# A change to a kernel

A Trainium2 kernel in Tile. Each change is traced through the code before it is run; then its result is given, and at the end why.

## The inputs

From the reference program:

~~~python
kernel_name = 'mk_adj_resnorm_d2_adj_512_b98d68'
def setup_inputs(seed: int = 0):
    np.random.seed(seed)
    _w = jnp.asarray
    def _rec_inputs():
        import jax
        import jax.numpy as jnp
        _gk = jax.random.key(seed)
        x = -0.0002928 + 1 * jax.random.normal(jax.random.fold_in(_gk, 1), (32, 512, 512), jnp.float32)
        _a = jax.random.bernoulli(jax.random.fold_in(_gk, 2), 0.0625, (512, 512))
        _a = jnp.logical_or(_a, jnp.swapaxes(_a, -1, -2))
        _a = jnp.logical_or(_a, jnp.eye(512, dtype=bool))
        _af = _a.astype(jnp.float32)
        adj = _af
        return x, adj
    x, adj = _rec_inputs()
    def _L0_gnn_setup():
        import jax, jax.numpy as jnp
        import numpy as np
        B, N, D = (4, 2048, 512)
        H, HD = (8, 64)
        key = jax.random.key(seed)
        ks = jax.random.split(key, 6)
        x = jax.random.normal(ks[0], (B, N, D), dtype=jnp.float32)
        adj = (jax.random.uniform(ks[1], (N, N)) < 0.1).astype(jnp.float32)
        adj = jnp.maximum(adj, jnp.eye(N, dtype=jnp.float32))
        s = 0.02
        Wq = jax.random.normal(ks[2], (D, H * HD), dtype=jnp.float32) * s
        Wk = jax.random.normal(ks[3], (D, H * HD), dtype=jnp.float32) * s
        Wv = jax.random.normal(ks[4], (D, H * HD), dtype=jnp.float32) * s
        bq = jnp.zeros((H * HD,), dtype=jnp.float32)
        bk = jnp.zeros((H * HD,), dtype=jnp.float32)
        bv = jnp.zeros((H * HD,), dtype=jnp.float32)
        return {'x': x, 'adj': adj, 'Wq': Wq, 'bq': bq, 'Wk': Wk, 'bk': bk, 'Wv': Wv, 'bv': bv}
    _L0_gnn_all = _L0_gnn_setup()
    _L0_gnn_in = {k: v for k, v in _L0_gnn_all.items() if k in ('Wq', 'bq', 'Wk', 'bk', 'Wv', 'bv', )}
    del _L0_gnn_all
    def _L1_gnn_setup():
        import jax, jax.numpy as jnp
        import numpy as np
        B, N, D, O = (8, 4096, 512, 512)
        key = jax.random.key(seed)
        k1, k2, k3, k4 = jax.random.split(key, 4)
        x = jax.random.normal(k1, (B, N, D), dtype=jnp.float32)
        adj = jax.random.uniform(k2, (N, N), dtype=jnp.float32)
        weight = jax.random.normal(k3, (D, O), dtype=jnp.float32) * 0.02
        bias = jax.random.normal(k4, (O,), dtype=jnp.float32) * 0.02
        return {'x': x, 'adj': adj, 'weight': weight, 'bias': bias}
    _L1_gnn_all = _L1_gnn_setup()
    _L1_gnn_in = {k: v for k, v in _L1_gnn_all.items() if k in ('weight', 'bias', )}
    del _L1_gnn_all
    return {
        "x": x,
        "adj": adj,
        "L0_gnn_Wq": _L0_gnn_in["Wq"],
        "L0_gnn_bq": _L0_gnn_in["bq"],
        "L0_gnn_Wk": _L0_gnn_in["Wk"],
        "L0_gnn_bk": _L0_gnn_in["bk"],
        "L0_gnn_Wv": _L0_gnn_in["Wv"],
        "L0_gnn_bv": _L0_gnn_in["bv"],
        "L1_gnn_weight": _L1_gnn_in["weight"],
        "L1_gnn_bias": _L1_gnn_in["bias"],
    }
~~~

## The kernel

This version passes the check below.

~~~python
from contextlib import ExitStack
import concourse.bass as bass
import concourse.tile as tile
from concourse import mybir
from concourse.masks import make_identity
from concourse._compat import with_exitstack
FP = mybir.dt.float32
FR = mybir.dt.float32r
I32 = mybir.dt.int32
U8 = mybir.dt.uint8
AF = mybir.ActivationFunctionType
ALU = mybir.AluOpType
AX = mybir.AxisListType
EPS = 1e-5
NEG = -1.0e9
P = 128
HD = 64
EPSILON = 2.0 ** -12
SHRINK = 1.0 - 2.0 ** -13
SQ = 32
TURNS = 6
GROUP = 4
BOUND = 1.0e20
def load_row(nc, pool, v, name):
    t = pool.tile([P, v.shape[0]], FP, name=name)
    nc.sync.dma_start(t, bass.AP(tensor=v.tensor, offset=v.offset, ap=[[0, P], [1, v.shape[0]]]))
    return t
def load_col(nc, pool, v, name):
    t = pool.tile([P, v.shape[0] // P], FP, name=name)
    nc.sync.dma_start(t, v.rearrange("(c p) -> p c", p=P))
    return t
def load_weight(pool, w, name, queue):
    t = pool.tile([P, w.shape[0] // P, w.shape[1]], FP, name=name)
    queue.dma_start(t, w.rearrange("(c p) f -> p c f", p=P))
    return t
@with_exitstack
def general_kernel(ctx: ExitStack, tc, x, adj, Wq, bq, Wk, bk, Wv, bv, W1, b1, out):
    nc = tc.nc
    B, N, D = x.shape
    H = Wq.shape[1] // HD
    NB, DB = N // P, D // P
    root = float(HD) ** 0.5
    consts = ctx.enter_context(tc.tile_pool(name="g_consts", bufs=1))
    work = ctx.enter_context(tc.tile_pool(name="g_work", bufs=1))
    psum = ctx.enter_context(tc.tile_pool(name="g_psum", bufs=1, space=bass.MemoryType.PSUM))
    ident = consts.tile([P, P], FP, name="g_ident")
    make_identity(nc, ident)
    eps = consts.tile([P, 1], FP, name="g_eps")
    nc.gpsimd.memset(eps, EPS)
    wq = load_weight(consts, Wq, "g_wq", nc.scalar)
    wk = load_weight(consts, Wk, "g_wk", nc.sync)
    wv = load_weight(consts, Wv, "g_wv", nc.scalar)
    w1 = load_weight(consts, W1, "g_w1", nc.scalar)
    bq_c = load_col(nc, consts, bq, "g_bq")
    bk_c = load_col(nc, consts, bk, "g_bk")
    bv_r = load_row(nc, consts, bv, "g_bv")
    b1_r = load_row(nc, consts, b1, "g_b1")
    adj_s = consts.tile([P, NB, N], FP, name="g_adj")
    nc.sync.dma_start(adj_s, adj.rearrange("(c p) m -> p c m", p=P))
    mask = consts.tile([P, NB, N], FP, name="g_mask")
    nc.vector.tensor_scalar(mask, adj_s, 0.0, NEG * root, op0=ALU.is_equal, op1=ALU.mult)
    def transpose(dst, src):
        for c in range(NB):
            pt = psum.tile([P, NB, P], FP, name="g_pt")
            for m in range(NB):
                nc.tensor.transpose(pt[:, m, :], src[:, c, m * P:(m + 1) * P], ident)
            nc.vector.tensor_copy(dst[:, :, c * P:(c + 1) * P], pt)
    def product(dst, left, right, bias=None, col=None):
        for r in range(NB):
            pm = psum.tile([P, N], FP, name="g_pm")
            for d in range(DB):
                nc.tensor.matmul(pm, left[:, d, r * P:(r + 1) * P], right[:, d, :],
                                 start=(d == 0), stop=(d == DB - 1))
            if bias is not None:
                nc.vector.tensor_add(dst[:, r, :], pm, bias)
            elif col is not None:
                nc.vector.tensor_scalar(dst[:, r, :], pm, col[:, r:r + 1], None, op0=ALU.add)
            else:
                nc.vector.tensor_copy(dst[:, r, :], pm)
    def norm(rows):
        stat = work.tile([P, NB, 2], FP, name="g_stat")
        for c in range(NB):
            st = work.tile([P, nc.vector.BN_STATS_DIM], FP, name="g_bnst")
            nc.vector.bn_stats(st, rows[:, c, :])
            nc.vector.bn_aggr(stat[:, c, :], st)
        rstd = work.tile([P, NB], FP, name="g_rstd")
        nc.scalar.activation(rstd, stat[:, :, 1], AF.Sqrt, bias=eps)
        nc.vector.reciprocal(rstd, rstd)
        for c in range(NB):
            nc.vector.tensor_scalar(rows[:, c, :], rows[:, c, :], stat[:, c, 0:1], rstd[:, c:c + 1],
                                    op0=ALU.subtract, op1=ALU.mult)
    adjT = consts.tile([P, NB, N], FP, name="g_adjT")
    transpose(adjT, adj_s)
    with tc.For_i(0, B, 1) as b:
        rows = work.tile([P, NB, D], FP, name="g_x")
        nc.sync.dma_start(rows, x[bass.ds(b, 1)].rearrange("o (c p) d -> p (o c) d", p=P))
        flip = work.tile([P, NB, N], FP, name="g_flip")
        transpose(flip, rows)
        q = work.tile([P, NB, N], FP, name="g_q")
        k = work.tile([P, NB, N], FP, name="g_k")
        v = work.tile([P, NB, D], FP, name="g_v")
        product(q, wq, flip, col=bq_c)
        product(k, wk, flip, col=bk_c)
        product(v, flip, wv, bias=bv_r)
        for c in range(NB):
            for h in range(H):
                lanes, hp = slice((h % 2) * HD, (h % 2 + 1) * HD), h // 2
                ps = psum.tile([P, N], FP, name="g_ps")
                nc.tensor.matmul(ps, q[lanes, hp, c * P:(c + 1) * P], k[lanes, hp, :], start=True, stop=True)
                neg = work.tile([P, N], FP, name="g_neg")
                nmax = work.tile([P, 1], FP, name="g_nmax")
                total = work.tile([P, 1], FP, name="g_sum")
                nc.vector.tensor_tensor_reduce(neg, ps, mask[:, c, :], scale=-1.0 / root, scalar=3.0e38,
                                               op0=ALU.add, op1=ALU.min, accum_out=nmax)
                e = work.tile([P, 1, N], FP, name="g_e")
                nc.scalar.activation(e[:, 0, :], neg, AF.Exp, bias=nmax, scale=-1.0, accum_out=total)
                pt = psum.tile([P, NB, P], FP, name="g_pt")
                for j in range(NB):
                    nc.tensor.transpose(pt[:, j, :], e[:, 0, j * P:(j + 1) * P], ident)
                et = work.tile([P, NB, P], FP, name="g_et")
                nc.vector.tensor_copy(et, pt)
                po = psum.tile([P, HD], FP, name="g_po")
                for j in range(NB):
                    nc.tensor.matmul(po, et[:, j, :], v[:, j, h * HD:(h + 1) * HD],
                                     start=(j == 0), stop=(j == NB - 1))
                nc.vector.reciprocal(total, total)
                att = work.tile([P, HD], FP, name="g_att")
                nc.vector.tensor_scalar(att, po, total, None, op0=ALU.mult)
                row = rows[:, c, h * HD:(h + 1) * HD]
                nc.vector.tensor_add(row, row, att)
        norm(rows)
        y = work.tile([P, NB, N], FP, name="g_flip")
        product(y, rows, adjT)
        for c in range(NB):
            nc.vector.tensor_add(rows[:, c, :], rows[:, c, :], b1_r)
        z = work.tile([P, NB, D], FP, name="g_v")
        product(z, y, w1)
        nc.vector.tensor_add(rows, rows, z)
        norm(rows)
        nc.sync.dma_start(out[bass.ds(b, 1)].rearrange("o (c p) d -> p (o c) d", p=P), rows)
def gnn_resnorm_kernel(tc, *args):
    nc = tc.nc
    with tc.tile_pool(name="verdict", bufs=1) as keep:
        verdict = keep.tile([1, 1], I32, name="verdict")
        fast_kernel(tc, verdict, *args)
        amiss = nc.values_load(verdict[0:1, 0:1], min_val=0, max_val=1,
                               skip_runtime_bounds_check_because="it is a comparison's result, 0 or 1")
        with tc.If(amiss > 0):
            general_kernel(tc, *args)
HIGH, REST, BOTH = 0, 1, 2
@with_exitstack
def fast_kernel(ctx: ExitStack, tc, verdict, x, adj, Wq, bq, Wk, bk, Wv, bv, W1, b1, out):
    nc = tc.nc
    B, N, D = x.shape
    H = Wq.shape[1] // HD
    HP = H // 2
    NB = N // P
    DB = D // P
    assert N == 512 and D == 512 and H * HD == D and B > 3
    root = float(HD) ** 0.5
    consts = ctx.enter_context(tc.tile_pool(name="consts", bufs=1))
    work = ctx.enter_context(tc.tile_pool(name="work", bufs=2))
    psum = ctx.enter_context(tc.tile_pool(name="psum", bufs=1, space=bass.MemoryType.PSUM))
    passing = ctx.enter_context(tc.tile_pool(name="passing", bufs=2, space=bass.MemoryType.DRAM))
    ctx.enter_context(tc.manual_schedule())
    def bank(*shape):
        return psum.tile([P, *shape], FP, name="bank", tag="bank", bufs=8)
    def plain(t):
        return t.bitcast(FP)
    X, IN = {}, {}
    def rows_tile(b):
        if b == B - 1:
            return work.tile([P, NB, D], FP, name="xlast", tag="wv", bufs=1)
        return work.tile([P, NB, D], FP, name="xs", bufs=2)
    def load(b):
        X[b] = rows_tile(b)
        nc.sync.dma_start(X[b], x[b].rearrange("(c p) d -> p c d", p=P))
    def load_block(b, c):
        IN[b, c] = work.tile([P, D], FP, name="xin", tag="turn", bufs=TURNS)
        (nc.scalar if c % 2 else nc.sync).dma_start(IN[b, c], x[b, c * P:(c + 1) * P, :])
    def load_squares(b, d):
        if b < B:
            IN[b, d] = work.tile([P, N // SQ, SQ], FP, name="xin", tag="turn", bufs=TURNS)
            place_squares(IN[b, d], x[b], d)
    def place_squares(t, rows, d):
        for i in range(P // SQ):
            cols = rows[:, d * P + i * SQ:d * P + (i + 1) * SQ]
            nc.sync.dma_start(t[i * SQ:(i + 1) * SQ, :, :], cols.rearrange("(j r) f -> r j f", r=SQ))
    RAW = {}
    def load_raw(which, w, m):
        if m % 2 == 0:
            RAW[which, m // 2] = work.tile([P, 2, DB, P], FP, name="e", bufs=8)
        nc.sync.dma_start(RAW[which, m // 2][:, m % 2, :, :],
                          w[:, m * P:(m + 1) * P].rearrange("(c p) f -> p c f", p=P))
    def load_halves(which, w, name, bufs):
        for i in range(2):
            RAW[which, i] = work.tile([P, 2, D], FP, name=name, bufs=bufs)
            nc.sync.dma_start(RAW[which, i], w[2 * i * P:2 * (i + 1) * P, :].rearrange("(c p) f -> p c f", p=P))
    load_block(0, 0)
    load_raw("q", Wq, 0)
    for c in range(1, NB):
        load_block(0, c)
    load_raw("k", Wk, 0)
    bq_c = load_col(nc, consts, bq, "bq_c")
    bk_c = load_col(nc, consts, bk, "bk_c")
    for m in range(1, DB):
        load_raw("q", Wq, m)
        load_raw("k", Wk, m)
    adj_s = work.tile([P, NB, N // SQ, SQ], FP, name="xs", bufs=2)
    for c in range(NB):
        place_squares(adj_s[:, c, :, :], adj, c)
    load_halves("v", Wv, "e", 8)
    bv_r = load_row(nc, consts, bv, "bv_r")
    ident = consts.tile([P, P], FP, name="ident")
    make_identity(nc, ident)
    ones = consts.tile([P, 1], FP, name="ones")
    nc.gpsimd.memset(ones, 1.0)
    eps = consts.tile([P, 1], FP, name="eps")
    nc.gpsimd.memset(eps, EPS)
    zero = consts.tile([P, 1], FP, name="zero")
    nc.gpsimd.memset(zero, 0.0)
    watched = consts.tile([P, 2, NB, GROUP], FP, name="watched")
    nc.gpsimd.memset(watched, 0.0)
    adjT = work.tile([P, NB, N], FR, name="adjT", bufs=1)
    inexact = consts.tile([P, NB], FP, name="inexact")
    gap = consts.tile([P, NB, N], U8, name="gap")
    def adjacency(c):
        turned = work.tile([P, N], FP, name="attT")
        nc.vector.transpose(turned, adj_s[:, c, :, :].rearrange("p j f -> p (j f)"))
        nc.scalar.activation(adjT[:, c, :], turned, AF.Copy)
        nc.vector.tensor_scalar(gap[:, c, :], turned, 0.0, None, op0=ALU.is_equal)
    def look_for_low_half(c):
        kept = work.tile([P, N], FR, name="kept", tag="turn", bufs=TURNS)
        squares = adj_s[:, c, :, :].rearrange("p j f -> p (j f)")
        nc.scalar.activation(kept, squares, AF.Copy)
        cut = work.tile([P, N], FP, name="attT")
        nc.vector.tensor_tensor(cut, squares, plain(kept), op=ALU.not_equal)
        nc.vector.tensor_reduce(inexact[:, c:c + 1], cut, axis=AX.X, op=ALU.add)
    XT, QT, KT, V = {}, {}, {}, {}
    PAIRS = GROUP // 2
    def split_high(high, a):
        nc.scalar.activation(high, a, AF.Copy, scale=EPSILON * SHRINK)
    def split_rest(rest, high, a):
        nc.vector.scalar_tensor_tensor(rest, plain(high), -1.0 / EPSILON, a, op0=ALU.mult, op1=ALU.add)
    def split_both(both, high, rest, engine=nc.gpsimd):
        engine.tensor_sub(both, plain(high), plain(rest))
    def split_weight(high, rest, w):
        nc.scalar.activation(high, w, AF.Copy, scale=SHRINK / EPSILON)
        nc.vector.scalar_tensor_tensor(rest, w, 1.0 / EPSILON, plain(high), op0=ALU.mult, op1=ALU.subtract)
    def both_of_weight(both, high, rest):
        nc.vector.scalar_tensor_tensor(both, plain(high), -EPSILON, plain(rest), op0=ALU.mult, op1=ALU.add)
    def both_of_weight_beside(both, rest, w):
        temp = work.tile([P, N], FR, name="temp", tag="turn", bufs=TURNS)
        nc.scalar.activation(temp, w, AF.Copy, scale=SHRINK)
        nc.gpsimd.tensor_sub(both, plain(rest), plain(temp))
    def factors():
        return [work.tile([P, DB, N], FR, name=f"factors{f}", bufs=1) for f in (HIGH, REST, BOTH)]
    def x_transpose(c):
        if c == 0:
            XT[0] = factors()
        pt = bank(DB, P)
        for d in range(DB):
            nc.tensor.transpose(pt[:, d, :], IN[0, c][:, d * P:(d + 1) * P], ident)
        high, rest = (XT[0][f][:, :, c * P:(c + 1) * P] for f in (HIGH, REST))
        split_high(high, pt)
        split_rest(rest, high, pt)
    def x_both(c, engine):
        split_both(*(XT[0][f][:, :, c * P:(c + 1) * P] for f in (BOTH, HIGH, REST)), engine)
    TURN = {}
    def turn_squares(b, d):
        TURN[b, d] = work.tile([P, N], FP, name="turn", bufs=TURNS)
        nc.vector.transpose(TURN[b, d], IN.pop((b, d)).rearrange("p j f -> p (j f)"))
    def split_x(b, d):
        if d == 0:
            XT[b] = factors()
        high, rest, both = (XT[b][f][:, d, :] for f in range(3))
        a = TURN.pop((b, d))
        split_high(high, a)
        split_rest(rest, high, a)
        split_both(both, high, rest)
    def turns(b):
        return [(turn_squares, b, d) for d in range(DB)] if b < B else []
    def splits_of_x(b):
        return [(split_x, b, d) for d in range(DB)] if b < B else []
    SEQUENCE = [(which, m) for m in range(DB) for which in "qk"]
    CHUNK, KEPT = {}, {}
    AHEAD = 3
    MADE = {}
    def chunk():
        return work.tile([P, 3, DB, P], FR, name="stream", bufs=AHEAD)
    def make_chunk(n):
        which, m = SEQUENCE[n]
        if n < DB:
            made = early[:, n, :, :, :]
        elif n < DB + AHEAD:
            made = chunk()
        else:
            made = work.tile([P, 3, DB, P], FR, name="last_chunk", tag="xs", bufs=2)
        MADE[n] = CHUNK[0, which, m] = made
        split_weight(made[:, HIGH, :, :], made[:, REST, :, :], RAW[which, m // 2][:, m % 2, :, :])
    def finish_chunk(n):
        made = MADE[n]
        both_of_weight(made[:, BOTH, :, :], made[:, HIGH, :, :], made[:, REST, :, :])
    def keep_chunk(n):
        which, m = SEQUENCE[n]
        KEPT[which, m] = passing.tile([P, 3, DB, P], FP, name=f"kept_{which}{m}", bufs=1)
        nc.sync.dma_start(KEPT[which, m], plain(MADE.pop(n)))
    def fetch_chunk(n):
        b, (which, m) = n // len(SEQUENCE), SEQUENCE[n % len(SEQUENCE)]
        if b >= B:
            return
        CHUNK[b, which, m] = chunk()
        nc.sync.dma_start(plain(CHUNK[b, which, m]), KEPT[which, m])
    def one_pass(f, pm, left, right):
        for d in range(DB):
            nc.tensor.matmul(pm, left(f, d), right(f, d), start=(f != REST and d == 0),
                             stop=(f != HIGH and d == DB - 1))
    def three_passes(near, far, left, right):
        for f, pm in ((HIGH, near), (REST, near), (BOTH, far)):
            one_pass(f, pm, left, right)
    def finish_projection(b, which, m, near, far):
        bias, store = {"q": (bq_c, QT), "k": (bk_c, KT)}[which]
        t = store[b, m] = work.tile([P, N], FP, name=which, tag=f"{which}{m // PAIRS}", bufs=PAIRS)
        nc.scalar.activation(t, near, AF.Identity, bias=bias[:, m:m + 1], scale=1.0 + EPSILON)
        nc.vector.tensor_add(t, far, t)
    def project(b, which, m):
        n = b * len(SEQUENCE) + SEQUENCE.index((which, m))
        near, far = bank(N), bank(N)
        w, xt = CHUNK.pop((b, which, m)), XT[b]
        three_passes(near, far, lambda f, d: w[:, f, d, :], lambda f, d: xt[f][:, d, :])
        if b > 0:
            fetch_chunk(n + AHEAD)
        finish_projection(b, which, m, near, far)
    def project_first_two():
        ends = []
        xt = XT[0]
        for which, m in SEQUENCE[:2]:
            ends.append((CHUNK[0, which, m], bank(N), bank(N)))
        for fs in ((HIGH, REST), (BOTH,)):
            for w, near, far in ends:
                for f in fs:
                    one_pass(f, far if f == BOTH else near, lambda f, d: w[:, f, d, :], lambda f, d: xt[f][:, d, :])
        return [(finish_projection, 0, which, m, near, far) for (which, m), (w, near, far) in zip(SEQUENCE, ends)]
    def project_values(b, r):
        near, far = bank(N), bank(N)
        xt = XT[b]
        three_passes(near, far, lambda f, d: xt[f][:, d, r * P:(r + 1) * P], lambda f, d: wv[:, f, d, :])
        t = V[b, r] = work.tile([P, N], FP, name="v", bufs=NB)
        nc.vector.scalar_tensor_tensor(t, near, 1.0 + EPSILON, bv_r, op0=ALU.mult, op1=ALU.add)
        nc.vector.tensor_add(t, far, t)
    def projections(b):
        return [(project, b, which, m) for which, m in SEQUENCE] if b < B else []
    def values(b):
        return [(project_values, b, r) for r in range(NB)] if b < B else []
    STAT, RSTD, SHIFT, HIGHS, LOWS = {}, {}, {}, {}, {}
    def statistics(b, which, c):
        if b + which not in STAT:
            STAT[b + which] = work.tile([P, 2 * NB, 2], FP, name="stat", bufs=3)
            RSTD[b + which] = work.tile([P, 2 * NB], FP, name="rstd", bufs=3)
            SHIFT[b + which] = work.tile([P, 2 * NB], FP, name="shift", bufs=3)
        st = work.tile([P, nc.vector.BN_STATS_DIM], FP, name="bnst")
        nc.vector.bn_stats(st, X[b][:, c, :])
        nc.vector.bn_aggr(STAT[b + which][:, which * NB + c, :], st)
    def square_root(t, slots):
        nc.scalar.activation(RSTD[t][:, slots], STAT[t][:, slots, 1], AF.Sqrt, bias=eps)
    def invert_root(t, slots):
        rstd = RSTD[t][:, slots]
        nc.vector.reciprocal(rstd, rstd)
        nc.vector.scalar_tensor_tensor(SHIFT[t][:, slots], STAT[t][:, slots, 0], -1.0, rstd,
                                       op0=ALU.mult, op1=ALU.mult)
    def normalise(t, slot):
        row = X[t - slot // NB][:, slot % NB, :]
        nc.scalar.activation(row, row, AF.Identity, bias=SHIFT[t][:, slot:slot + 1],
                             scale=RSTD[t][:, slot:slot + 1])
    def split(b, d):
        cols = X[b][:, :, d * P:(d + 1) * P]
        room = d // PAIRS if b == B - 2 else 0
        high = work.tile([P, NB, P], FR, name="high", tag=f"q{room}", bufs=PAIRS)
        low = work.tile([P, NB, P], FR, name="low", tag=f"k{room}", bufs=PAIRS)
        HIGHS[b, d], LOWS[b, d] = high, low
        nc.scalar.activation(high, cols, AF.Copy)
        if b == B - 2:
            nc.vector.tensor_sub(low, cols, plain(high))
        else:
            nc.gpsimd.tensor_sub(low, cols, plain(high))
    def store(b, blocks=None):
        for c in blocks or ():
            nc.sync.dma_start(out[b, c * P:(c + 1) * P, :], X[b][:, c, :])
        if blocks is None:
            nc.sync.dma_start(out[b].rearrange("(c p) d -> p c d", p=P), X[b])
    YT = {}
    def split_y(b, d, pm, engine=nc.gpsimd):
        high, rest, both = (YT[b][f][:, d, :] for f in range(3))
        split_high(high, pm)
        split_rest(rest, high, pm)
        split_both(both, high, rest, engine)
    def aggregate(b, d):
        if d == 0:
            YT[b] = factors()
        pm = bank(N)
        parts = [part[:, m, :] for part in (HIGHS.pop((b, d)), LOWS.pop((b, d))) for m in range(NB)]
        for n, part in enumerate(parts):
            nc.tensor.matmul(pm, part, adjT[:, n % NB, :], start=(n == 0), stop=(n == 2 * NB - 1))
        if b < B - 2 and d + PAIRS < DB:
            split(b, d + PAIRS)
        split_y(b, d, pm)
    def split_rows(b, c):
        halves = work.tile([P, 2, D], FR, name="halves", tag="e", bufs=8)
        high, low = halves[:, 0, :], halves[:, 1, :]
        HIGHS[b, c], LOWS[b, c] = high, low
        row = X[b][:, c, :]
        nc.scalar.activation(high, row, AF.Copy)
        nc.vector.tensor_sub(low, row, plain(high))
    def add_bias(b, c):
        nc.gpsimd.tensor_add(X[b][:, c, :], X[b][:, c, :], b1_r)
    def aggregate_rows(b):
        banks = [bank(N) for _ in range(DB)]
        for c in range(NB):
            for d, pm in enumerate(banks):
                for part in (LOWS[b, c], HIGHS[b, c]):
                    nc.tensor.matmul(pm, part[:, d * P:(d + 1) * P], adjT[:, c, :],
                                     start=(c == 0 and part is LOWS[b, c]), stop=(c == NB - 1 and part is HIGHS[b, c]))
        YT[b] = factors()
        for d, pm in enumerate(banks):
            split_y(b, d, pm, nc.gpsimd if d < 2 else nc.vector)
    def convolve(b, r):
        near, far = bank(N), bank(N)
        yt = YT[b]
        three_passes(near, far, lambda f, d: yt[f][:, d, r * P:(r + 1) * P], lambda f, d: w1[:, f, d, :])
        row = X[b][:, r, :]
        nc.vector.scalar_tensor_tensor(row, near, 1.0 + EPSILON, row, op0=ALU.mult, op1=ALU.add)
        nc.vector.tensor_add(row, far, row)
    def aggregation(b):
        return [[(f, b, d) for d in range(DB)] if b >= 0 else [] for f in (split, aggregate)]
    def convolution(b):
        return [(convolve, b, r) for r in range(NB)] if b >= 0 else []
    E, ES, OUT, AT, ROWS, PART, INVERSE, TURNED, PASSED = ({} for _ in range(9))
    def scores(b, g):
        later = []
        for hp in range(g * PAIRS, (g + 1) * PAIRS):
            for j in range(NB):
                e = E[b, hp, j] = work.tile([P, 2, N], FP, name="e", bufs=8)
                ps = [bank(N) for _ in range(2)]
                for s in range(2):
                    lanes = slice(s * HD, (s + 1) * HD)
                    keys, queries = KT[b, hp][lanes, :], QT[b, hp][lanes, :]
                    nc.tensor.matmul(ps[s], keys[:, j * P:(j + 1) * P], queries, start=True, stop=True)
                for s in range(2):
                    nc.vector.scalar_tensor_tensor(e[:, s, :], gap[:, j, :], NEG * root, ps[s],
                                                   op0=ALU.mult, op1=ALU.add)
                nc.scalar.activation(e, e, AF.Exp, scale=1.0 / root)
            added = [(add_exponentials, b, hp, j) for j in range(1, NB)]
            if hp % PAIRS:
                later = added
            else:
                run(added)
        return later
    def add_exponentials(b, hp, j):
        if j == 1:
            ES[b, hp] = work.tile([P, 2, N], FP, name="es", bufs=PAIRS)
        nc.gpsimd.tensor_add(ES[b, hp], ES[b, hp] if j > 1 else E[b, hp, 0], E[b, hp, j])
    def attend(b, hp):
        po = bank(N)
        for j in range(NB):
            e = E.pop((b, hp, j))
            for s in range(2):
                h = 2 * hp + s
                nc.tensor.matmul(po[s * HD:(s + 1) * HD, :], V[b, j][:, h * HD:(h + 1) * HD], e[:, s, :],
                                 start=(j == 0), stop=(j == NB - 1))
        OUT[b, hp] = po
    def turn_out(b, hp):
        po = OUT.pop((b, hp))
        at = AT[b, hp] = work.tile([P, N], FP, name="attT")
        if b == B - 1:
            nc.scalar.activation(at, po, AF.Copy)
            return
        nc.vector.transpose(at, po)
        TURNED[b, hp] = passing.tile([P, N], FP, name="turned")
        nc.sync.dma_start(TURNED[b, hp], at)
    def fetch_rows(b, hp):
        rows = ROWS[b, hp] = work.tile([P, NB, P], FP, name="rows")
        turned = TURNED.pop((b, hp)).rearrange("(i r) (c j f) -> j r c i f", r=SQ, c=NB, f=SQ)
        for j in range(P // SQ):
            nc.sync.dma_start(rows[j * SQ:(j + 1) * SQ, :, :].rearrange("p c (i f) -> p c i f", f=SQ), turned[j])
    def fold_squares(b, hp):
        if hp % PAIRS == 0:
            PART[b, hp // PAIRS] = work.tile([P, P // SQ, NB, GROUP], FP, name="part", bufs=1)
        part = PART[b, hp // PAIRS]
        es = ES.pop((b, hp))
        squares = [work.tile([P, N], FP, name="square", tag="turn", bufs=TURNS) for _ in range(2)]
        for s in range(2):
            nc.vector.transpose(squares[s], es[:, s, :])
        for s in range(2):
            nc.vector.tensor_reduce(part[:, :, :, 2 * (hp % PAIRS) + s].rearrange("p i c -> p c i"),
                                    squares[s].rearrange("p (c i f) -> p c i f", c=NB, f=SQ), axis=AX.X,
                                    op=ALU.add)
        if hp % PAIRS == PAIRS - 1:
            PASSED[b, hp // PAIRS] = passing.tile([P, P // SQ, NB * GROUP], FP, name="passed")
            nc.sync.dma_start(PASSED[b, hp // PAIRS], part.rearrange("p i c h -> p i (c h)"))
    def fetch_parts(b, g):
        part = PART[b, g].rearrange("p a c h -> p a (c h)")
        passed = PASSED.pop((b, g)).rearrange("(a r) i x -> i r a x", r=SQ)
        for i in range(P // SQ):
            nc.sync.dma_start(part[i * SQ:(i + 1) * SQ, :, :], passed[i])
    def add_up(b, g):
        both = work.tile([P, 2, NB, GROUP], FP, name="inverse")
        total, inverse = both[:, 0, :, :], both[:, 1, :, :]
        nc.vector.tensor_reduce(total, PART.pop((b, g)).rearrange("p a c h -> p c h a"), axis=AX.X, op=ALU.add)
        nc.vector.reciprocal(inverse, total)
        nc.gpsimd.tensor_add(watched, watched, both)
        INVERSE[b, g] = inverse
    def inverse_of(b, hp):
        first = 2 * hp % GROUP
        return INVERSE[b, 2 * hp // GROUP][:, :, first:first + 2]
    def scale_rows(b, hp):
        rows, inverse = ROWS[b, hp], inverse_of(b, hp)
        for c in range(NB):
            for s in range(2):
                part = rows[:, c, s * HD:(s + 1) * HD]
                nc.scalar.activation(part, part, AF.Identity, bias=zero, scale=inverse[:, c, s:s + 1])
    def add_rows(b, hp):
        cols = X[b][:, :, hp * P:(hp + 1) * P]
        nc.gpsimd.tensor_add(cols, cols, ROWS.pop((b, hp)))
    def turn_back(b, hp):
        pt = OUT[b, hp] = bank(NB, 2, HD)
        for c in range(NB):
            nc.tensor.transpose(pt[:, c, :, :], AT[b, hp][:, c * P:(c + 1) * P], ident)
    def last_residual(b, hp):
        pt = OUT.pop((b, hp))
        nc.vector.tensor_mul(pt, pt, inverse_of(b, hp)[:, :, :, None].to_broadcast([P, NB, 2, HD]))
        cols = X[b][:, :, hp * P:(hp + 1) * P]
        nc.vector.tensor_add(cols, pt.rearrange("p c s d -> p c (s d)"), cols)
    def judge():
        seen = consts.tile([P, 3], FP, name="seen")
        nc.vector.tensor_reduce(seen[:, 0:2], watched.rearrange("p k c h -> p k (c h)"), axis=AX.X, op=ALU.add)
        nc.vector.tensor_reduce(seen[:, 2:3], inexact, axis=AX.X, op=ALU.add)
        well = consts.tile([P, 4], FP, name="well")
        nc.vector.tensor_scalar(well[:, 0:2], seen[:, 0:2], BOUND, None, op0=ALU.is_le)
        nc.vector.tensor_scalar(well[:, 2:3], seen[:, 2:3], 0.0, None, op0=ALU.is_equal)
        nc.vector.tensor_reduce(well[:, 3:4], well[:, 0:3], axis=AX.X, op=ALU.min)
        return well[:, 3:4]
    def run(units):
        for unit in units:
            unit[0](*unit[1:])
    still = work.tile([P, N], FP, name="attT")[:, 0:P]
    nc.vector.memset(still, 0.0)
    pm = bank(P)
    def stay_warm(times):
        for _ in range(times):
            nc.tensor.matmul(pm, still, still, start=True, stop=True)
    early = work.tile([P, DB, 3, DB, P], FR, name="early", tag="w1", bufs=1)
    stay_warm(7)
    x_transpose(0)
    x_both(0, nc.gpsimd)
    make_chunk(0)
    stay_warm(2)
    for c in range(1, NB):
        x_transpose(c)
        x_both(c, nc.gpsimd if c < NB - 1 else nc.vector)
        stay_warm(1)
    stay_warm(2)
    make_chunk(1)
    finish_chunk(0)
    finish_chunk(1)
    def load_last_weight():
        RAW["w1"] = work.tile([P, DB, D], FP, name="xs", bufs=2)
        nc.sync.dma_start(RAW["w1"], W1.rearrange("(c p) f -> p c f", p=P))
    def split_values_weight(d):
        w = RAW["v", d // 2][:, d % 2, :]
        split_weight(wv[:, HIGH, d, :], wv[:, REST, d, :], w)
        both_of_weight_beside(wv[:, BOTH, d, :], wv[:, REST, d, :], w)
    def split_last_weight(d):
        split_weight(w1[:, HIGH, d, :], w1[:, REST, d, :], RAW["w1"][:, d, :])
        both_of_weight(w1[:, BOTH, d, :], w1[:, HIGH, d, :], w1[:, REST, d, :])
    def norm(t, which):
        if t - which < 0:
            return []
        lo, hi = which * NB, (which + 1) * NB
        return [(square_root, t, slice(lo, hi)), (invert_root, t, slice(lo, hi))] + [
            (normalise, t, slot) for slot in range(lo, hi)]
    def folds(b, g):
        return [(fold_squares, b, hp) for hp in range(g * PAIRS, (g + 1) * PAIRS)]
    def survey(b, which=1):
        return [(statistics, b, which, c) for c in range(NB)] if b >= 0 else []
    def residuals(b, g):
        return [[(f, b, hp) for hp in range(g * PAIRS, (g + 1) * PAIRS)] for f in (scale_rows, add_rows)]
    def biases(b):
        return [(add_bias, b, c) for c in range(NB)] if b >= 0 else []
    def merge(units, behind):
        merged = []
        for k in range(max(len(units), len(behind))):
            merged += units[k:k + 1] + (behind[k] if k < len(behind) else [])
        return merged
    def take_scores(b, g):
        run(scores(b, g))
    def iteration(b):
        units = projections(b + 1)
        scaled, added = residuals(b, 0)
        later_scaled, later_added = residuals(b, 1)
        turned, divided = turns(b + 2), splits_of_x(b + 2)
        splits, gathered = aggregation(b - 1)
        squares = [(load_squares, b + 2, d) for d in range(DB)]
        folded = folds(b, 1)
        attend(b, 0)
        turn_out(b, 0)
        run(survey(b - 2)[NB - 1:])
        attend(b, 1)
        turn_out(b, 1)
        if b > 0:
            fetch_parts(b, 0)
        take_scores(b, 1)
        fetch_rows(b, 0)
        fetch_rows(b, 1)
        if b == 0:
            seen = [(look_for_low_half, c) for c in range(NB)]
            run(merge(units[:4], [[(fold_squares, b, 1), (fetch_parts, b, 0)], seen[:2], seen[2:],
                                  [(add_up, b, 0)] + folded[:1]]))
        else:
            old, young = norm(b - 1, 1), norm(b - 1, 0)
            spare = [(split_last_weight, d) for d in range(DB)] if b == 1 else []
            roots = slice(0, 2 * NB if b > 1 else NB)
            if b == 1:
                run(survey(0, 0))
            run(merge(units[:4], [[(add_up, b, 0)], folded[:1] + [(square_root, b - 1, roots)],
                                  [(invert_root, b - 1, roots)] + old[2:] + spare[:2],
                                  ([(store, b - 2)] if b > 1 else []) + young[2:] + spare[2:]]))
        attend(b, 2)
        run(folded[1:])
        turn_out(b, 2)
        if b == 0:
            load_last_weight()
        load(b)
        attend(b, 3)
        turn_out(b, 3)
        fetch_parts(b, 1)
        run(scaled)
        later = scores(b + 1, 0)
        run(added + later)
        run(merge(units[4:], [[(fetch_rows, b, 2), (fetch_rows, b, 3)], [(add_up, b, 1)], [(fold_squares, b + 1, 0)], []]))
        units = values(b + 1)
        run(merge(units, [splits[:1], splits[1:2] + [(fold_squares, b + 1, 1)] + squares, later_scaled,
                          later_added]))
        if b == B - 2:
            load(B - 1)
        run(merge(gathered, [turned[:1], turned[1:2], turned[2:3], turned[3:] + biases(b - 1)]))
        fresh, seen = survey(b, 0), survey(b - 1)
        if b == B - 2:
            seen = []
        if b > 0:
            run(merge(convolution(b - 1)[:NB if b < B - 2 else NB // 2],
                      [fresh[:2], fresh[2:], seen[:2], seen[2:3]]))
        run(divided)
    def last_halves(b):
        splits, gathered = aggregation(b - 1)
        attend(b, 0)
        turn_out(b, 0)
        attend(b, 1)
        turn_out(b, 1)
        take_scores(b, 1)
        turn_back(b, 0)
        turn_back(b, 1)
        fetch_parts(b, 0)
        run(norm(b - 1, 0) + convolution(b - 2)[NB // 2:] + splits)
        attend(b, 2)
        turn_out(b, 2)
        attend(b, 3)
        turn_out(b, 3)
        turn_back(b, 2)
        turn_back(b, 3)
        run([(add_up, b, 0)] + folds(b, 1) + [(fetch_parts, b, 1), (last_residual, b, 0), (last_residual, b, 1)])
        run(merge(gathered, [[unit] for unit in survey(b - 2)]) + norm(b - 1, 1))
        store(b - 2)
        run([(add_up, b, 1), (last_residual, b, 2), (last_residual, b, 3)])
    units = projections(0)
    ends = project_first_two()
    for n in range(2, 4):
        make_chunk(n)
        finish_chunk(n)
    run(ends)
    adjacency(0)
    wv = work.tile([P, 3, DB, N], FR, name="wv", bufs=1)
    for n in range(2, len(units)):
        if n + 2 < len(units):
            make_chunk(n + 2)
            finish_chunk(n + 2)
        run(units[n:n + 1])
        if n < 5:
            adjacency(n - 1)
        if n > 3:
            split_values_weight(n - 4)
    for n in range(AHEAD):
        keep_chunk(n)
    for d in range(2):
        load_squares(1, d)
    for n in range(AHEAD, len(units)):
        keep_chunk(n)
    for d in range(2, DB):
        load_squares(1, d)
    for n in range(AHEAD):
        fetch_chunk(len(SEQUENCE) + n)
    w1 = work.tile([P, 3, DB, N], FR, name="w1", bufs=1)
    b1_r = load_row(nc, consts, b1, "b1_r")
    take_scores(0, 0)
    run(merge(values(0), [[unit] for unit in turns(1)]))
    run(splits_of_x(1))
    fold_squares(0, 0)
    for b in range(B - 1):
        iteration(b)
    last_halves(B - 1)
    t = B - 1
    rest, final = convolution(t - 1), convolution(t)
    ahead, seen, next_ = norm(t, 0), survey(t - 1), norm(t, 1)
    run(biases(t - 1) + survey(t, 0) + ahead[:2])
    for c in range(NB):
        run(ahead[2 + c:3 + c])
        split_rows(t, c)
        run(rest[c:c + 1] + seen[c:c + 1])
    for c in range(NB):
        add_bias(t, c)
    run(next_[:2])
    aggregate_rows(t)
    run(next_[2:])
    store(t - 1)
    well = judge()
    for table, name, shape in ((STAT, "stat", (2 * NB, 2)), (RSTD, "rstd", (2 * NB,)), (SHIFT, "shift", (2 * NB,))):
        table[t + 1] = work.tile([P, *shape], FP, name=name, bufs=3)
    for r, unit in enumerate(final):
        run([unit])
        statistics(t, 1, r)
        slot = slice(NB + r, NB + r + 1)
        square_root(t + 1, slot)
        invert_root(t + 1, slot)
        if r == NB - 1:
            row = X[t][:, r, :]
            nc.vector.tensor_scalar(row, row, STAT[t + 1][:, NB + r, 0:1], RSTD[t + 1][:, NB + r:NB + r + 1],
                                    op0=ALU.subtract, op1=ALU.mult)
        else:
            normalise(t + 1, NB + r)
        store(t, [r])
        if r == 1:
            pm = bank(N)
            nc.tensor.matmul(pm[0:1, 0:1], well, ones[:, 0:1], start=True, stop=True)
            nc.vector.tensor_scalar(verdict, pm[0:1, 0:1], P - 0.5, None, op0=ALU.is_lt)
_INS = ["x", "adj", "L0_gnn_Wq", "L0_gnn_bq", "L0_gnn_Wk", "L0_gnn_bk", "L0_gnn_Wv", "L0_gnn_bv",
        "L1_gnn_weight", "L1_gnn_bias"]
def kernel(**inputs):
    import numpy as np
    import concourse.bacc as bacc
    from concourse.bass_utils import run_bass_kernel_spmd
    nc = bacc.Bacc("TRN2", target_bir_lowering=False, num_devices=1)
    arrays, args = {}, []
    for name in _INS:
        a = np.ascontiguousarray(inputs[name])
        arrays[f"in_{name}_dram"] = a
        args.append(nc.dram_tensor(f"in_{name}_dram", a.shape, mybir.dt.from_np(a.dtype), kind="ExternalInput").ap())
    shape = arrays["in_x_dram"].shape
    args.append(nc.dram_tensor("out_dram", shape, FP, kind="ExternalOutput").ap())
    with tile.TileContext(nc) as tc:
        gnn_resnorm_kernel(tc, *args)
    r = run_bass_kernel_spmd(nc, [arrays], core_ids=[0])
    return r.results[0]["out_dram"]
~~~

## The check

Each version is built for the chip and then run in the instruction-level simulator with its race detector on. The run must end, and the outputs must be finite and agree with the reference within bounds. A version can fail by a data race, a semaphore race, a deadlock, NaN or inf, wrong values, a read of memory that it has not written, or a refusal by the build. The simulator fills memory that was never written with NaN and refuses most reads of bytes that still belong to an earlier tile. Tile gives a tile its slot at its first write; tiles of one tag take their slots in the order in which the code first writes them, while other ready work may be reordered; a deadlock over slots is found when the kernel is built.

## Change 1, to the kernel above

~~~diff
--- before.py
+++ after.py
@@ -379,10 +379,7 @@
         low = work.tile([P, NB, P], FR, name="low", tag=f"k{room}", bufs=PAIRS)
         HIGHS[b, d], LOWS[b, d] = high, low
         nc.scalar.activation(high, cols, AF.Copy)
-        if b == B - 2:
-            nc.vector.tensor_sub(low, cols, plain(high))
-        else:
-            nc.gpsimd.tensor_sub(low, cols, plain(high))
+        (nc.vector if b == B - 2 or d >= PAIRS else nc.gpsimd).tensor_sub(low, cols, plain(high))
     def store(b, blocks=None):
         for c in blocks or ():
             nc.sync.dma_start(out[b, c * P:(c + 1) * P, :], X[b][:, c, :])
@@ -423,13 +420,23 @@
         YT[b] = factors()
         for d, pm in enumerate(banks):
             split_y(b, d, pm, nc.gpsimd if d < 2 else nc.vector)
+    def finish_row(b, r, near, far):
+        row = X[b][:, r, :]
+        nc.vector.scalar_tensor_tensor(row, near, 1.0 + EPSILON, row, op0=ALU.mult, op1=ALU.add)
+        nc.vector.tensor_add(row, far, row)
     def convolve(b, r):
         near, far = bank(N), bank(N)
         yt = YT[b]
         three_passes(near, far, lambda f, d: yt[f][:, d, r * P:(r + 1) * P], lambda f, d: w1[:, f, d, :])
-        row = X[b][:, r, :]
-        nc.vector.scalar_tensor_tensor(row, near, 1.0 + EPSILON, row, op0=ALU.mult, op1=ALU.add)
-        nc.vector.tensor_add(row, far, row)
+        finish_row(b, r, near, far)
+    def convolve_two(b):
+        ends = [(r, bank(N), bank(N)) for r in range(2)]
+        yt = YT[b]
+        for f in (HIGH, REST, BOTH):
+            for r, near, far in ends:
+                one_pass(f, far if f == BOTH else near, lambda f, d: yt[f][:, d, r * P:(r + 1) * P],
+                         lambda f, d: w1[:, f, d, :])
+        return [(finish_row, b, r, near, far) for r, near, far in ends]
     def aggregation(b):
         return [[(f, b, d) for d in range(DB)] if b >= 0 else [] for f in (split, aggregate)]
     def convolution(b):
@@ -563,14 +570,13 @@
     finish_chunk(0)
     finish_chunk(1)
     def load_last_weight():
-        RAW["w1"] = work.tile([P, DB, D], FP, name="xs", bufs=2)
-        nc.sync.dma_start(RAW["w1"], W1.rearrange("(c p) f -> p c f", p=P))
+        nc.sync.dma_start(plain(w1[:, REST, :, :]), W1.rearrange("(c p) f -> p c f", p=P))
     def split_values_weight(d):
         w = RAW["v", d // 2][:, d % 2, :]
         split_weight(wv[:, HIGH, d, :], wv[:, REST, d, :], w)
         both_of_weight_beside(wv[:, BOTH, d, :], wv[:, REST, d, :], w)
     def split_last_weight(d):
-        split_weight(w1[:, HIGH, d, :], w1[:, REST, d, :], RAW["w1"][:, d, :])
+        split_weight(w1[:, HIGH, d, :], w1[:, REST, d, :], plain(w1[:, REST, d, :]))
         both_of_weight(w1[:, BOTH, d, :], w1[:, HIGH, d, :], w1[:, REST, d, :])
     def norm(t, which):
         if t - which < 0:
@@ -603,7 +609,7 @@
         folded = folds(b, 1)
         attend(b, 0)
         turn_out(b, 0)
-        run(survey(b - 2)[NB - 1:])
+        run(survey(b - 2)[NB // 2:])
         attend(b, 1)
         turn_out(b, 1)
         if b > 0:
@@ -611,64 +617,68 @@
         take_scores(b, 1)
         fetch_rows(b, 0)
         fetch_rows(b, 1)
+        look = []
+        if b < 2:
+            look = [(look_for_low_half, c) for c in range(b * PAIRS, (b + 1) * PAIRS)]
         if b == 0:
-            seen = [(look_for_low_half, c) for c in range(NB)]
-            run(merge(units[:4], [[(fold_squares, b, 1), (fetch_parts, b, 0)], seen[:2], seen[2:],
-                                  [(add_up, b, 0)] + folded[:1]]))
+            run(merge(units[:4], [[(fold_squares, b, 1), (fetch_parts, b, 0)], [], [(add_up, b, 0)], folded[:1]]))
         else:
             old, young = norm(b - 1, 1), norm(b - 1, 0)
-            spare = [(split_last_weight, d) for d in range(DB)] if b == 1 else []
             roots = slice(0, 2 * NB if b > 1 else NB)
             if b == 1:
                 run(survey(0, 0))
             run(merge(units[:4], [[(add_up, b, 0)], folded[:1] + [(square_root, b - 1, roots)],
-                                  [(invert_root, b - 1, roots)] + old[2:] + spare[:2],
-                                  ([(store, b - 2)] if b > 1 else []) + young[2:] + spare[2:]]))
+                                  [(invert_root, b - 1, roots)] + old[2:],
+                                  ([(store, b - 2)] if b > 1 else []) + young[2:]]))
         attend(b, 2)
-        run(folded[1:])
         turn_out(b, 2)
+        run(look)
         if b == 0:
             load_last_weight()
         load(b)
         attend(b, 3)
         turn_out(b, 3)
-        fetch_parts(b, 1)
         run(scaled)
         later = scores(b + 1, 0)
         run(added + later)
-        run(merge(units[4:], [[(fetch_rows, b, 2), (fetch_rows, b, 3)], [(add_up, b, 1)], [(fold_squares, b + 1, 0)], []]))
+        weight = [(split_last_weight, d) for d in range(DB)] if b == 1 else []
+        run(merge(units[4:], [folded[1:] + [(fetch_rows, b, 2), (fetch_rows, b, 3), (fetch_parts, b, 1)], [],
+                              [(fold_squares, b + 1, 0)] + weight[:1], weight[1:2]]))
         units = values(b + 1)
-        run(merge(units, [splits[:1], splits[1:2] + [(fold_squares, b + 1, 1)] + squares, later_scaled,
-                          later_added]))
+        run(merge(units, [splits[:1] + weight[2:3], splits[1:2] + [(add_up, b, 1), (fold_squares, b + 1, 1)] + squares,
+                          weight[3:] + later_scaled, later_added]))
         if b == B - 2:
             load(B - 1)
-        run(merge(gathered, [turned[:1], turned[1:2], turned[2:3], turned[3:] + biases(b - 1)]))
+        shift = biases(b - 1)
+        run(merge(gathered, [turned[:1], turned[1:2] + shift[:1], turned[2:3] + shift[1:2], turned[3:] + shift[2:]]))
         fresh, seen = survey(b, 0), survey(b - 1)
         if b == B - 2:
-            seen = []
-        if b > 0:
-            run(merge(convolution(b - 1)[:NB if b < B - 2 else NB // 2],
-                      [fresh[:2], fresh[2:], seen[:2], seen[2:3]]))
+            run(merge(convolution(b - 1)[:NB // 2], [fresh[:2], fresh[2:]]))
+        elif b > 0:
+            run(merge(convolution(b - 1), [[], fresh[:2], fresh[2:], seen[:2]]))
         run(divided)
     def last_halves(b):
         splits, gathered = aggregation(b - 1)
+        young = norm(b - 1, 0)
         attend(b, 0)
         turn_out(b, 0)
         attend(b, 1)
         turn_out(b, 1)
+        fetch_parts(b, 0)
+        add_up(b, 0)
         take_scores(b, 1)
         turn_back(b, 0)
         turn_back(b, 1)
-        fetch_parts(b, 0)
-        run(norm(b - 1, 0) + convolution(b - 2)[NB // 2:] + splits)
+        run(young[:1] + [(last_residual, b, 0), (last_residual, b, 1)] + young[1:2] + folds(b, 1)[:1])
+        run(convolution(b - 2)[NB // 2:] + young[2:] + splits)
         attend(b, 2)
         turn_out(b, 2)
         attend(b, 3)
         turn_out(b, 3)
         turn_back(b, 2)
         turn_back(b, 3)
-        run([(add_up, b, 0)] + folds(b, 1) + [(fetch_parts, b, 1), (last_residual, b, 0), (last_residual, b, 1)])
-        run(merge(gathered, [[unit] for unit in survey(b - 2)]) + norm(b - 1, 1))
+        run(folds(b, 1)[1:] + [(fetch_parts, b, 1)])
+        run(merge(gathered, [[unit, shift] for unit, shift in zip(survey(b - 2), biases(b - 1))]) + norm(b - 1, 1))
         store(b - 2)
         run([(add_up, b, 1), (last_residual, b, 2), (last_residual, b, 3)])
     units = projections(0)
@@ -700,6 +710,7 @@
         fetch_chunk(len(SEQUENCE) + n)
     w1 = work.tile([P, 3, DB, N], FR, name="w1", bufs=1)
     b1_r = load_row(nc, consts, b1, "b1_r")
+    work.tile([P, NB, D], FP, name="xs", bufs=2)
     take_scores(0, 0)
     run(merge(values(0), [[unit] for unit in turns(1)]))
     run(splits_of_x(1))
@@ -710,21 +721,20 @@
     t = B - 1
     rest, final = convolution(t - 1), convolution(t)
     ahead, seen, next_ = norm(t, 0), survey(t - 1), norm(t, 1)
-    run(biases(t - 1) + survey(t, 0) + ahead[:2])
+    run(survey(t, 0) + ahead[:2])
     for c in range(NB):
-        run(ahead[2 + c:3 + c])
+        run(ahead[2 + c:3 + c] + rest[c:c + 1])
         split_rows(t, c)
-        run(rest[c:c + 1] + seen[c:c + 1])
     for c in range(NB):
         add_bias(t, c)
-    run(next_[:2])
+    run(seen + next_[:2])
     aggregate_rows(t)
     run(next_[2:])
     store(t - 1)
     well = judge()
     for table, name, shape in ((STAT, "stat", (2 * NB, 2)), (RSTD, "rstd", (2 * NB,)), (SHIFT, "shift", (2 * NB,))):
         table[t + 1] = work.tile([P, *shape], FP, name=name, bufs=3)
-    for r, unit in enumerate(final):
+    for r, unit in enumerate(convolve_two(t) + final[2:]):
         run([unit])
         statistics(t, 1, r)
         slot = slice(NB + r, NB + r + 1)
~~~

### Trace

1. The hunks, in order.
 - `split`: `low` is made on vector when `d >= PAIRS`.
 - `finish_row` and `convolve_two`: four PSUM banks for rows 0 and 1.
 - `load_last_weight`: the DMA goes into `w1[:, REST]`, tag "w1", instead of an "xs" tile. `split_last_weight` reads it there.
 - `iteration`:
   - `survey(b - 2)` now runs from `NB // 2`.
   - `look_for_low_half` is divided over b = 0 and 1 (tags "turn", "attT", "xs").
   - `folded[1:]`, `fetch_parts(b, 1)` and `add_up(b, 1)` move later (tags "es", "part", "turn", "inverse").
   - Weight splits and biases move.
 - `last_halves`: `fetch_parts`, `add_up`, residuals, folds and biases move.
 - Prologue: an "xs" tile that is never written.
 - Tail: biases, surveys and residual convolutions are reordered. `convolve_two(t) + final[2:]` replaces `final`.

2. `split`. `low` is FR in SBUF, and `cols` and `plain(high)` are SBUF. `nc.vector.tensor_sub` already has this form for b == B-2. All operands span 128 partitions and start in quadrant 0. Closed.

3. `convolve_two`. The lambdas capture `r`, but `one_pass` consumes them inside the same loop trip. Per row, HIGH starts `near` and REST stops it, and BOTH starts and stops `far`. Each accumulation group has its own bank, so no first matmul clears another group's bits, as the Trainium skill's PSUM page requires. The returned list has 2 units and `final[2:]` has 2, so r runs 0..3. The four banks of `aggregate_rows` are read by `split_y` before `YT` is used. Closed.

4. `w1`. Its tile() call comes before iteration 0, so the name exists when `load_last_weight` runs. The "w1" slot was held by `early`, whose readers, `project_first_two`, `project` and `keep_chunk(0..3)` among them, all precede in code. The DMA shapes are [128,4,512] on both sides with dtype FP. In `split_weight(w1[:, HIGH, d], w1[:, REST, d], plain(w1[:, REST, d]))`, the activation reads the raw weight and writes HIGH. The vector op then computes w/EPSILON - high over w, element on identical element. `both_of_weight` needs only high and rest. The 2x_2P overlap hazard needs a single-source op, and this op has two tensor sources. At b = 1 the four units fall after projections 6 and 7 and values 0 and 2, all before `convolution(0)`. Closed.

5. "xs", bufs=2. Before the first load, `adj_s` and `last_chunk` hold the slots. The unwritten tile takes none, since a slot comes at the first write. `load(0)` takes the place of `last_chunk`, free after `project` and `keep_chunk(7)`. `adj_s` is read by `look` for c = 0,1 in iteration 0 and c = 2,3 in iteration 1, and `run(look)` stands before `load(1)`. `load(2)` follows `store(0)`. `inexact` gets all four columns before `judge`. Closed.

6. "turn", six slots. At `look`, no IN or TURN tile is alive. Two `kept` tiles fit. At the values stage two squares and four IN tiles make six, and each TURN tile follows a released one. Closed.

7. Surveys. Iteration 1 runs `seen[:2]` for X[0], and iteration 2 runs `survey(0)[2:]` before `square_root(1, 0:8)`. Iteration B-2 runs no `seen`, and `last_halves` surveys all four rows of B-3. `convolve` r writes row r before its statistics are read. Closed.

8. Biases. Does a bias reach X[b-1] before its high and low parts are taken? `aggregate(b-1, 1)` issues `split(b-1, 3)`, and `merge` puts `shift[:1]` behind it. In `last_halves` all `splits` precede the biases. The removed `biases(t - 1)` is replaced by the zip there, so each row is added once. Closed.

9. "es", bufs=2. In iteration b, `take_scores(b, 1)` makes ES[b,2] and ES[b,3], and `folded[:1]` reads ES[b,2]. `scores(b + 1, 0)` then writes ES[b+1,0] in that place. `later` writes ES[b+1,1] by gpsimd, but the other slot still holds ES[b,3]. Its reader `fold_squares(b, 3)` now comes after `project(b+1, "q", 2)` in the following merge. Is that a cycle? The gpsimd add waits for vector transposes. Vector reaches them after the projection's add, which needs PE, scalar and XT made earlier, with no later gpsimd work. With per-engine order alone this wait resolves, so gpsimd stalls but does not hang here.

10. "part", `name="part", bufs=1`, untouched by the diff. The tile is made when `hp % PAIRS == 0`. The passing order was `add_up(b, 1)` behind the sixth projection, then `fold_squares(b + 1, 0)` behind the seventh. The new order for b = 0 is:
 - behind units[4]: `fold_squares(0, 3)` completes PART[0,1], then the fetch_rows calls, then `fetch_parts(0, 1)` writes it back;
 - behind units[5]: nothing;
 - behind units[6]: `fold_squares(1, 0)` makes PART[1,0] and its `nc.vector.tensor_reduce(part[...])` is the first write;
 - behind values 0: a split;
 - behind values 1: `add_up(0, 1)`, whose `nc.vector.tensor_reduce(total, PART.pop((b, g))...)` is the last read of PART[0,1].

11. Does anything release PART[0,1] earlier? Its accessors are the folds' reductions, the DMA out to `passed`, the DMAs back, and that last reduction. Only `add_up` pops it, and its `total` has no earlier copy. The one slot is therefore needed by a vector instruction that stands before the vector instruction that frees it. Vector is a strict FIFO queue by the Trainium skill's TensorE page, so in written order the first reduction waits for ever for the second.

12. Can the second be brought forward? It has no data dependence on `fold_squares(1, 0)`, so a scheduler free to reorder ready work could take it first. The kernel enters `tc.manual_schedule()`, whose name and the hand interleaving by `merge` point to written order being kept. The printed lines do not define it. Elsewhere each `add_up` precedes the next pair's first fold: `add_up(b, 0)` stands before `folded[:1]` in both branches, and in `last_halves` it precedes `folds(b, 1)`. The inversion in step 10 is the only one, and it repeats for every b from 0 to B-2.

13. `last_halves`. `fetch_parts(b, 0)` and `add_up(b, 0)` come before `folds(b, 1)[:1]`, so "part" is free there. `last_residual(b, 0)` and `(b, 1)` follow `turn_back` and the inverse. `add_up(b, 1)` precedes the last two residuals. Closed.

14. Weighing. Arithmetic, initialisation and banks hold. The "es" inversion crosses engines and resolves. The "part" inversion lies on one engine with one slot, and is met first in iteration 0. The forecast is a slot deadlock, found when the kernel is built. The doubt is whether the builder may still lift `add_up` over the blocked fold.

Verdict before the run: it deadlocks (chance of passing: 20 in 100).

### Result

The version deadlocked.

~~~text
DeadlockException: Deadlock detected!
Tile part_1020 (needed by I-1025, InstTensorReduce from kernel.py::501) is waiting for a slot of tag 'part' (without tag= or offset=, a tile's tag is its name) of pool 'work' (bufs=1); all of that tag's slots are held by part_805.
Tile bank_1146 (needed by I-1155, InstMatmult from kernel.py::316) is waiting for a slot of tag 'bank' (without tag= or offset=, a tile's tag is its name) of pool 'psum' (bufs=8); all of that tag's slots are held by bank_1028, bank_1046, bank_1047, bank_1063, bank_1064, bank_1112, bank_1113, bank_1145.
If the tiles on a line above must be live at the same time, raise bufs= for their tag or give some of them another tag.
  line 768, in kernel: with tile.TileContext(nc) as tc:
~~~

## Trying a fix

Steps 10 to 12 found it: I-1025, the InstTensorReduce that first writes part_1020, waits on the one "part" slot, held by part_805 until `add_up(b, 1)`. The repair puts that call directly before `(fold_squares, b + 1, 0)`; the bank line likely follows from the stalled vector queue.

~~~diff
--- before.py
+++ after.py
@@ -644,7 +644,7 @@
         weight = [(split_last_weight, d) for d in range(DB)] if b == 1 else []
         run(merge(units[4:], [folded[1:] + [(fetch_rows, b, 2), (fetch_rows, b, 3), (fetch_parts, b, 1)], [],
-                              [(fold_squares, b + 1, 0)] + weight[:1], weight[1:2]]))
+                              [(add_up, b, 1), (fold_squares, b + 1, 0)] + weight[:1], weight[1:2]]))
         units = values(b + 1)
-        run(merge(units, [splits[:1] + weight[2:3], splits[1:2] + [(add_up, b, 1), (fold_squares, b + 1, 1)] + squares,
+        run(merge(units, [splits[:1] + weight[2:3], splits[1:2] + [(fold_squares, b + 1, 1)] + squares,
                           weight[3:] + later_scaled, later_added]))
         if b == B - 2:
~~~

The last read of PART[b, 1] now precedes the first write of PART[b + 1, 0], and `fetch_parts(b, 1)` still precedes that read by two projections. "inverse" keeps its alternation, with the older tile's `scale_rows` calls already issued. No "es" tile appears in the message, which supports step 9. The remaining risk is a fault later than the first deadlock: the moved biases, the "xs" tile never written, or the four banks that `convolve_two` takes at once. Chance of passing: 85 in 100.

The patched version was refused by the build.

~~~text
DOES NOT COMPILE: [INTERNAL_ERROR] [NCC_INLA001] Unhandled exception with message: === BIR verification failed ===
Reason: Instruction output is consumed by FP32r matmult I-1852 but is not rounded to FP32r
Instruction: I-835
Opcode: DMACopy
Instruction Source: (DMACopy: I-835)Source Kernel "kernel:"File "kernel.py",line 573
Output index: 0
Argument AP:
Access Pattern: [[6144,128],[512,4],[1,512]]
Offset: 2048
Memory Location: {w1_431}@SB<0,97312>(128x24576)#Internal DebugInfo: <w1_431||[128, 3, 4, 512]>
[cut]
~~~

### A second try, on top of the first

The slot deadlock is gone, and a build refusal that it hid now shows; step 4 had closed this point. DMACopy I-835 writes w1_431 at offset 2048, which is 4 * 512 and so the start of `REST`. That is the new `load_last_weight`. It puts unrounded W1 into a location read by FP32r matmult I-1852, and the later overwrite by `split_weight` does not satisfy the verifier. The message is cut after the first frames. A repair has to stage W1 in FP tiles outside `w1`. "xs" has two slots, needed by `adj_s`, X[0] and X[1]. "turn" has six: in iteration 1, after `look`, four blocks of W1 leave two for each fold's squares. In iteration 0 the next four `load_squares` tiles would collide with them, so the load moves to b = 1.

~~~diff
--- before.py
+++ after.py
@@ -571,5 +571,7 @@
     finish_chunk(1)
     def load_last_weight():
-        nc.sync.dma_start(plain(w1[:, REST, :, :]), W1.rearrange("(c p) f -> p c f", p=P))
+        for d in range(DB):
+            RAW["w1", d] = work.tile([P, D], FP, name="raw_w1", tag="turn", bufs=TURNS)
+            nc.sync.dma_start(RAW["w1", d], W1[d * P:(d + 1) * P, :])
     def split_values_weight(d):
         w = RAW["v", d // 2][:, d % 2, :]
@@ -577,5 +579,5 @@
         both_of_weight_beside(wv[:, BOTH, d, :], wv[:, REST, d, :], w)
     def split_last_weight(d):
-        split_weight(w1[:, HIGH, d, :], w1[:, REST, d, :], plain(w1[:, REST, d, :]))
+        split_weight(w1[:, HIGH, d, :], w1[:, REST, d, :], RAW["w1", d])
         both_of_weight(w1[:, BOTH, d, :], w1[:, HIGH, d, :], w1[:, REST, d, :])
     def norm(t, which):
@@ -634,5 +636,5 @@
         turn_out(b, 2)
         run(look)
-        if b == 0:
+        if b == 1:
             load_last_weight()
         load(b)
~~~

Every write into `w1` is now an engine output in FR, as in the kernel that passed. Four W1 blocks and two squares make six "turn" tiles. By the `load_squares` calls only block 3 remains; with two squares and four IN tiles that makes seven, but the last IN tile can take a square's slot after its reduction, which stands earlier. No tag grows. The remaining risk is an unseen fault behind this refusal in the moved residuals or the tail. Chance of passing: 84 in 100.

The patched version passed the check.

The run confirms both repairs together: the order of `add_up` and the W1 blocks staged in "turn" pass the check, in the simulator and not on a chip. The patch cures the deadlock and the refusal. It gives up the delay of `add_up(b, 1)` past the last projection of `units[4:]` and the first two value projections, and the W1 load in iteration 0 straight into `w1`. A second "part" slot is another place to mend the deadlock; no run printed here tested it.

## Why change 1 failed

With one slot and the written order kept, the last read of a tile must stand before the next tile's first write when both are on the same in-order queue. The `bufs=1` comes from the code of `fold_squares`, and the in-order VectorE queue from the Trainium skill's TensorE page. Before the change, `[(add_up, b, 1)], [(fold_squares, b + 1, 0)]` kept that order.

The second fault has its own rule, shown by the build's message: a DMA of raw data from a kernel input into a location that an FP32r matmul reads must be rounded to FP32r. A DMA is not refused as such: `fetch_chunk` fills FR chunks by DMA from `KEPT`, a tile of the `passing` pool, and that stands in versions that pass. The verifier refused the DMA of raw W1, although `split_weight` writes the same elements before `convolve` reads them. A separate FP tile for the raw weight protected these lines before the change.

On a chip. The build stops while the instructions are being ordered, so no program exists and nothing reaches a chip.

The trace in hindsight. Steps 10 and 11 decided it. Step 10 has one false detail. Listing b = 0, it says "behind values 0: a split", but `aggregation(-1)` gives empty lists and nothing stands there. The deadlock does not depend on it.

Step 12 rested on a guess about `tc.manual_schedule()`, which the printed lines do not define. The first result settles that doubt for this kernel, since `add_up` was not lifted over the blocked fold. The first message lists no waiting "es" tile, and the blocked fold stands after `fold_squares(0, 3)`, so the "es" inversion of step 9 did resolve in iteration 0. The patched version keeps that inversion and passes.

Step 4 closed the raw weight in `w1` too early. It weighed shapes, lifetime and element overlap, but not whether a DMA of raw FP data may fill a location that FP32r matmuls read. The deadlock hid this from the first run. Step 5's unwritten "xs" tile stays in the patched version and did no harm there.

To carry over. When a change delays the last reader of a tile whose tag has `bufs=1`, list the next first write of that tag in code order across the iteration boundary. If that write now comes first on the same in-order engine and the written order is kept, the build deadlocks; cures are another slot for the tag, another tag for some of the tiles, or the last read standing before that write again. On two engines, follow the waits and see whether they close a cycle. When a change loads raw data from a kernel input into a tile that FP32r matmuls read, check also that the write rounds to FP32r, even if it is overwritten later.
